# A change to a kernel

A Trainium2 kernel in raw Bass for eight cores. Each change is traced through the code before it is run; then its result is given, and at the end why.

## The inputs

From the reference program:

~~~python
kernel_name = 'mk_seq_postln_d1_jaxref_1024_6d8f92'
def setup_inputs(seed: int = 0):
    np.random.seed(seed)
    _w = jnp.asarray
    def _L0_attn_setup():
        import jax, jax.numpy as jnp
        import numpy as np
        import math
        B, S, DM, H = (4, 4096, 1024, 16)
        HD = DM // H
        key = jax.random.key(seed)
        ks = jax.random.split(key, 5)
        def xavier(k, shape):
            bound = math.sqrt(6.0 / (shape[0] + shape[1]))
            return jax.random.uniform(k, shape, jnp.float32, -bound, bound)
        return {'x': jax.random.normal(ks[0], (B, S, DM), jnp.float32), 'Wq': xavier(ks[1], (DM, DM)), 'Wk': xavier(ks[2], (DM, DM)), 'Wv': xavier(ks[3], (DM, DM)), 'Wfc': xavier(ks[4], (DM, DM))}
    _L0_attn_in = _L0_attn_setup()
    def _L0_ffn_setup():
        import jax, jax.numpy as jnp
        import numpy as np
        B, S, DIM = (4, 4096, 1024)
        BASE_COUPLING = 0.1
        NUM_CYCLES = 3
        def _gelu(x):
            return jax.nn.gelu(x, approximate=False)
        def _coupling_net(h, w1, b1, w2, b2, w3, b3, w4, b4):
            h = _gelu(h @ w1 + b1)
            h = _gelu(h @ w2 + b2)
            h = _gelu(h @ w3 + b3)
            return jax.nn.sigmoid(h @ w4 + b4)
        def _global_net(h, w1, b1, w2, b2, w3, b3):
            h = _gelu(h @ w1 + b1)
            h = _gelu(h @ w2 + b2)
            return jax.nn.sigmoid(h @ w3 + b3)
        def _twist(x):
            o_r, o_i, p_r, p_i = jnp.split(x, 4, axis=-1)
            return jnp.concatenate([p_r, -p_i, -o_r, o_i], axis=-1)
        key = jax.random.key(seed)
        ks = jax.random.split(key, 9)
        d = DIM
        def w(k, fan_in, fan_out):
            return jax.random.normal(k, (fan_in, fan_out), dtype=jnp.float32) / np.sqrt(fan_in).astype(np.float32)
        inp = {'x': jax.random.normal(ks[0], (B, S, d), dtype=jnp.float32)}
        cn_dims = [(d, d), (d, d // 2), (d // 2, d // 4), (d // 4, 1)]
        for i, (a, b) in enumerate(cn_dims):
            inp[f'cn_w{i + 1}'] = w(ks[1 + i], a, b)
            inp[f'cn_b{i + 1}'] = jnp.zeros((b,), dtype=jnp.float32)
        gc_dims = [(d, d // 2), (d // 2, d // 4), (d // 4, 1)]
        for i, (a, b) in enumerate(gc_dims):
            inp[f'gc_w{i + 1}'] = w(ks[5 + i], a, b)
            inp[f'gc_b{i + 1}'] = jnp.zeros((b,), dtype=jnp.float32)
        inp['adaptive_range'] = jnp.full((1,), 0.2, dtype=jnp.float32)
        return inp
    _L0_ffn_in = _L0_ffn_setup()
    _d = {
        "L0_attn_x": _L0_attn_in["x"],
        "L0_attn_Wq": _L0_attn_in["Wq"],
        "L0_attn_Wk": _L0_attn_in["Wk"],
        "L0_attn_Wv": _L0_attn_in["Wv"],
        "L0_attn_Wfc": _L0_attn_in["Wfc"],
        "L0_ffn_cn_w1": _L0_ffn_in["cn_w1"],
        "L0_ffn_cn_b1": _L0_ffn_in["cn_b1"],
        "L0_ffn_cn_w2": _L0_ffn_in["cn_w2"],
        "L0_ffn_cn_b2": _L0_ffn_in["cn_b2"],
        "L0_ffn_cn_w3": _L0_ffn_in["cn_w3"],
        "L0_ffn_cn_b3": _L0_ffn_in["cn_b3"],
        "L0_ffn_cn_w4": _L0_ffn_in["cn_w4"],
        "L0_ffn_cn_b4": _L0_ffn_in["cn_b4"],
        "L0_ffn_gc_w1": _L0_ffn_in["gc_w1"],
        "L0_ffn_gc_b1": _L0_ffn_in["gc_b1"],
        "L0_ffn_gc_w2": _L0_ffn_in["gc_w2"],
        "L0_ffn_gc_b2": _L0_ffn_in["gc_b2"],
        "L0_ffn_gc_w3": _L0_ffn_in["gc_w3"],
        "L0_ffn_gc_b3": _L0_ffn_in["gc_b3"],
        "L0_ffn_adaptive_range": _L0_ffn_in["adaptive_range"],
    }
    _x0 = _d["L0_attn_x"]
    _d["L0_attn_x"] = jax.random.normal(jax.random.fold_in(jax.random.key(seed), 1), (16, 2048, 1024), dtype=_x0.dtype)
    del _x0
    return _d
~~~

## The kernel

This version passes the check below. Parts that the changes do not touch are left out, as marked.

~~~python
import numpy as np
from contextlib import ExitStack
import concourse.bass as bass
import concourse.mybir as mybir
from concourse.bass_utils import run_bass_kernel_spmd
F32 = mybir.dt.float32
BF16 = mybir.dt.bfloat16
AF = mybir.ActivationFunctionType
ALU = mybir.AluOpType
AX = mybir.AxisListType
NCORES = 8
NTOK = 4096
D = 1024
NB = 8
NU = 128
NT = 32
LN_EPS = 1e-5
NEG = -1.0e30
LAG_S = 18
LAG_T = 19
LAG_FC = 23
LAG_X = 25
NSLOT = 151
QKV_ORD = {0: 0, 1: 1, 2: 2, 4: 3, 5: 4, 6: 5, 8: 6, 9: 7, 10: 8, 12: 9, 13: 10, 14: 11}
F_FIRST = {0: 2, 1: 1, 2: 1}
DENSE = []
SLOT_D = [[] for _ in range(NSLOT)]
IDX = {}
def add_dense(kind, a, c, slot=None):
    IDX[(kind, a, c)] = len(DENSE)
    if slot is not None:
        SLOT_D[slot].append(len(DENSE))
    DENSE.append((kind, a, c))
def plan():
    f = 0
    for t in range(NSLOT):
        p, r = t % 16, t // 16
        if t >= LAG_FC and (t - LAG_FC) % 4 == 0 and (t - LAG_FC) // 4 < NT:
            j = (t - LAG_FC) // 4
            add_dense("FC", j, 0, t)
            add_dense("FC", j, 1, t)
        elif r < NB and p in QKV_ORD:
            for ch in (2 * QKV_ORD[p], 2 * QKV_ORD[p] + 1):
                add_dense("VQK"[ch // 8], r, ch % 8, t)
        elif r == NB and p in QKV_ORD:
            for _ in range(F_FIRST[p % 4]):
                add_dense("YZ"[f // 8], 0, f % 8, t)
                f += 1
    for n in range(1, NB):
        for f in range(16):
            add_dense("YZ"[f // 8], n, f % 8)
plan()
N_ATT_DENSE = IDX[("Y", 1, 0)]
EVN, ADDN, BANK, PREV = [], [], [], []
# ... lines 55 to 62 left out
def build_nc():
    nc = bass.Bass("TRN2", target_bir_lowering=False)
    es = ExitStack()
    def din(name, shape):
        return nc.dram_tensor(name, shape, F32, kind="ExternalInput")
    dxT = din("xT", [NB, 128, 4096])
    dxr = din("xr", [NTOK, D])
    dwq, dwk, dwv, dwfc = (din(n, [128, 8192]) for n in ("wq", "wk", "wv", "wfc"))
# ... lines 71 to 81 left out
    dout = nc.dram_tensor("out", [NTOK, D], F32, kind="ExternalOutput")
    sD_ = nc.dram_tensor("s_scr", [NT, 128, D], F32, kind="Internal")
    x1D = nc.dram_tensor("x1_scr", [NT, 128, D], BF16, kind="Internal")
    gD = nc.dram_tensor("g_scr", [NB, 1536], F32, kind="Internal")
    vD = nc.dram_tensor("v_scr", [2, 512, D], BF16, kind="Internal")
    BASE = (nc.sbuf_base + 63) // 64 * 64
    def at(name, cols, dtype, o):
        t = nc.alloc_sbuf_tensor_at(name, [128, cols], dtype, offset=BASE + o)
        assert BASE + o + cols * mybir.dt.size(dtype) <= nc.sbuf_top, name
        return t
    wq = at("wq", 8192, BF16, 0)
    wk = at("wk", 8192, BF16, 16384)
    wv = at("wv", 8192, BF16, 32768)
    wfc = at("wfc", 8192, BF16, 49152)
    xT = [at("xT%d" % i, 4096, BF16, 65536 + 8192 * i) for i in range(2)]
    Qs = at("Qs", 4096, BF16, 81920)
    Ks = at("Ks", 4096, BF16, 90112)
    QX = at("QX", 8192, BF16, 98304)
    KX = at("KX", 8192, BF16, 114688)
    V2 = [at("V2%d" % i, 4160, BF16, 131072 + 8320 * i) for i in range(2)]
    attT = at("attT", 4096, BF16, 164096)
    Pe = [at("Pe%d" % i, 512, BF16, 172288 + 1024 * i) for i in range(3)]
    Pn = [at("Pn%d" % i, 512, BF16, 175360 + 1024 * i) for i in range(2)]
    PT = [at("PT%d" % i, 512, BF16, 177408 + 1024 * i) for i in range(2)]
    ident = at("ident_sb", 128, BF16, 179456)
    nm = at("nm", 12, F32, 179712)
    ls = at("ls", 12, F32, 179776)
    rl = at("rl", 12, F32, 179840)
    xr = [at("xr%d" % i, 1024, F32, 180480 + 4096 * i) for i in range(2)]
# ... lines 111 to 113 left out
    Vs = [at("Vs%d" % i, 1024, BF16, 205056 + 2048 * i) for i in range(2)]
# ... lines 115 to 135 left out
    G = [at("G%d" % i, 1536, F32, 49152 + 6144 * i) for i in range(2)]
# ... lines 137 to 139 left out
    def col(name, cols, dtype):
        t = at(name, cols, dtype, co[0])
        co[0] += (cols * mybir.dt.size(dtype) + 31) // 32 * 32
        return t
# ... lines 144 to 156 left out
    def bank(name):
        return es.enter_context(nc.psum_tensor(name, [128, 512], F32))
    S = [bank("S0"), bank("S1")]
    TB = bank("T")
    AVB = bank("AV")
    XB = bank("X")
    DB = [bank("D0"), bank("D1"), bank("D2")]
# ... lines 164 to 167 left out
    def sem(name):
        return es.enter_context(nc.semaphore(name))
    def sems(name, k):
        return [sem(name + str(i)) for i in range(k)]
    sDN, sS, sT, sAV, sX, sL2, sL3, sL4, sGP = (
        sem(n) for n in ("sDN", "sS", "sT", "sAV", "sX", "sL2", "sL3", "sL4", "sGP"))
    sEXP, sEV, sPT, sAVe, sXe, sHA, sHB, sH2, sH3, sTH, sFA, sGA = (
        sem(n) for n in ("sEXP", "sEV", "sPT", "sAVe", "sXe", "sHA", "sHB", "sH2", "sH3",
                         "sTH", "sFA", "sGA"))
    sNM, sRC, sNORM, sAVo, sADD, sBN, sAG, sXB, sRED, sG, sM, sV, sA, sFN, sCO, sWN, sGC, sMB, sB = (
        sem(n) for n in ("sNM", "sRC", "sNORM", "sAVo", "sADD", "sBN", "sAG", "sXB", "sRED",
                         "sG", "sM", "sV", "sA", "sFN", "sCO", "sWN", "sGC", "sMB", "sB"))
    sRS, sCF, sPAD = sem("sRS"), sem("sCF"), sem("sPAD")
    dXT, dWA, dQK, dVs, dVl = sems("dXT", 2), sems("dWA", 4), sems("dQK", 2), sems("dVs", 2), sems("dVl", 2)
    dXR, dSst, dX1, dX1L = sems("dXR", 2), sems("dSst", 2), sems("dX1", 2), sems("dX1L", 2)
    dSL, dO = sems("dSL", 3), sems("dO", 3)
    dMK, dID, dPK, dW1, dW2, dG, dGs = (sem(n) for n in ("dMK", "dID", "dPK", "dW1", "dW2", "dG", "dGs"))
    B1C, B2C, B3C, GB1, GB2 = 0, 8, 12, 15, 19
    def tensor_program(te):
        def scores(u):
            b, uu = divmod(u, 16)
            if u == 0:
                te.wait_ge(dMK, 32)
            if uu % 8 == 0:
                te.wait_ge(dQK[uu // 8], 64 * (b + 1))
            if u >= 2:
                te.wait_ge(sEXP, u - 1)
            for g in range(4):
                o = (uu // 8) * 4096 + (uu % 8) * 4 + g
                mm = te.matmul(S[u % 2][:, g * 128:(g + 1) * 128],
                               bass.AP(QX, o, [[8192, 72], [32, 128]]),
                               bass.AP(KX, o, [[8192, 72], [32, 128]]),
                               start=True, stop=True)
            mm.then_inc(sS, 1)
        def transposes(u):
            te.wait_ge(sNORM, u + 1)
            if u == 0:
                te.wait_ge(dID, 16)
            else:
                te.wait_ge(sPT, u)
            for g in range(4):
                mm = te.transpose(TBh[:, g * 128:(g + 1) * 128],
                                  Pn[u % 2][:, g * 128:(g + 1) * 128], ident[:, :])
            mm.then_inc(sT, 1)
        def weighted_sum(u):
            b, uu = divmod(u, 16)
            if u == 0:
                te.wait_ge(sPAD, 1)
            if uu == 0:
                te.wait_ge(dVl[b % 2], 256 * (b // 2 + 1))
            te.wait_ge(sPT, u + 1)
            if u >= 1:
                te.wait_ge(sAVe, u)
                te.wait_ge(sAVo, u)
            for g in range(4):
                mm = te.matmul(AVB[:, g * 128:(g + 1) * 128],
                               V2[b % 2][:, (uu * 4 + g) * 64:(uu * 4 + g) * 64 + 128],
                               PT[u % 2][:, g * 128:(g + 1) * 128],
                               start=True, stop=True)
            mm.then_inc(sAV, 1)
        def x1_transposes(j):
            te.wait_ge(sXB, j + 1)
            if j >= 1:
                te.wait_ge(sXe, j)
            for k in range(8):
                mm = te.transpose(XBh[:, k * 128:(k + 1) * 128],
                                  x1b[j % 2][:, k * 128:(k + 1) * 128], ident[:, :])
            mm.then_inc(sX, 1)
        def dense(i):
            kind, a, c = DENSE[i]
            if PREV[i] is not None:
                te.wait_ge(sEV, EVN[PREV[i]])
                if ADDN[PREV[i]]:
                    te.wait_ge(sADD, ADDN[PREV[i]])
            if c == 0:
                if kind == "V":
                    te.wait_ge(dXT[a % 2], 16 * (a // 2 + 1))
                if kind in "VQK" and a == 0:
                    te.wait_ge(dWA["VQK".index(kind)], 16)
                if kind == "FC":
                    if a == 0:
                        te.wait_ge(dWA[3], 16)
                    te.wait_ge(sAVe, 4 * a + 4)
                    te.wait_ge(sAVo, 4 * a + 4)
                if kind == "Y":
                    te.wait_ge(dX1L[a % 2], 64 * (a // 2 + 1))
                    if a == 0:
                        te.wait_ge(dW1, 16)
                if kind == "Z" and a == 0:
                    te.wait_ge(sWN, 1)
            out = DB[BANK[i]][:, :]
            for k in range(8):
                if kind == "V":
                    l = xT[a % 2][:, k * 512 + (c // 2) * 128: k * 512 + (c // 2) * 128 + 128]
                    r = wv[:, k * 1024 + (c % 2) * 512: k * 1024 + (c % 2) * 512 + 512]
                elif kind == "FC":
                    l = attT[:, (a % 4) * 1024 + k * 128: (a % 4) * 1024 + k * 128 + 128]
                    r = wfc[:, k * 1024 + c * 512: k * 1024 + c * 512 + 512]
                else:
                    if kind == "Z" and k < 4:
                        l = w1n[:, k * 1024 + c * 128: k * 1024 + c * 128 + 128]
# ... lines 269 to 273 left out
                mm = te.matmul(out, l, r, start=(k == 0), stop=(k == 7))
            mm.then_inc(sDN, 1)
        def layer2(q, ks):
            n, c = divmod(q, 3)
            if ks[0] == 0:
                if q == 0:
                    te.wait_ge(sEXP, NU)
                    te.wait_ge(sPT, NU)
                    te.wait_ge(sAVe, NU)
                    te.wait_ge(sAVo, NU)
                    te.wait_ge(dW2, 96)
                else:
# ... lines 286 to 299 left out
        def layer3(q):
            if q == 0:
                te.wait_ge(sXe, NT)
                te.wait_ge(sEV, EVN[N_ATT_DENSE - 1])
                te.wait_ge(sADD, 2 * NT)
            else:
# ... lines 306 to 312 left out
        def layer4(q):
            te.wait_ge(sH3, 2 * q + 2)
            for k in range(2):
                mm = te.matmul(XB[:, :], w4[:, k * 128:(k + 1) * 128], h3[:, k * 512:(k + 1) * 512],
                               start=(k == 0), stop=(k == 1))
            mm.then_inc(sL4, 1)
        def global1():
            te.wait_ge(sGC, 1)
            te.wait_ge(sH2, 4)
            for m in range(4):
                for k in range(8):
                    mm = te.matmul(S[0][:, m * 2: m * 2 + 2], gw1[:, k * 512 + m * 128: k * 512 + m * 128 + 128],
                                   gc[:, k * 2: k * 2 + 2], start=(k == 0), stop=(k == 7))
            mm.then_inc(sGP, 1)
        def global2():
            te.wait_ge(sGA, 1)
            for m in range(2):
                for k in range(4):
                    mm = te.matmul(S[1][:, m * 2: m * 2 + 2], gw2[:, k * 256 + m * 128: k * 256 + m * 128 + 128],
                                   gh1[:, k * 2: k * 2 + 2], start=(k == 0), stop=(k == 3))
            mm.then_inc(sGP, 1)
        def global3():
            te.wait_ge(sGA, 2)
            for k in range(2):
                mm = te.matmul(TB[:, 0:2], gw3[:, k * 128:(k + 1) * 128], gh2[:, k * 2: k * 2 + 2],
                               start=(k == 0), stop=(k == 1))
            mm.then_inc(sGP, 1)
# ... lines 340 to 416 left out
            if n > 0:
                for i in f[5:6]:
                    dense(i)
    def scalar_program(a):
        def exps(u):
            a.wait_ge(sNM, u + 1)
            if u >= 3:
                a.wait_ge(sNORM, u - 2)
            for g in range(4):
                j = (u % 3) * 4 + g
                ins = a.activation(Pe[u % 3][:, g * 128:(g + 1) * 128], S[u % 2][:, g * 128:(g + 1) * 128],
                                   AF.Exp, bias=nm[:, j:j + 1], scale=1.0, accum_out=ls[:, j:j + 1])
            ins.then_inc(sEXP, 1)
        def evict(i):
            kind, b, c = DENSE[i]
            src = DB[BANK[i]][:, :]
            a.wait_ge(sDN, i + 1)
            if kind == "V":
                v = 4 * b + c // 2
                if v >= 2:
                    a.wait_ge(dVs[v % 2], 16 * (v // 2))
                a.activation(Vs[v % 2][:, (c % 2) * 512: (c % 2) * 512 + 512], src, AF.Copy).then_inc(sEV, 1)
            elif kind == "Q":
                if c == 0 and b >= 1:
                    a.wait_ge(dQK[1], 64 * b)
                a.activation(Qs[:, c * 512:(c + 1) * 512], src, AF.Copy, scale=0.125).then_inc(sEV, 1)
            elif kind == "K":
                a.activation(Ks[:, c * 512:(c + 1) * 512], src, AF.Copy).then_inc(sEV, 1)
            else:
                if b == 0 and kind == "Z":
                    a.wait_ge(dQK[1], 64 * NB)
                if b == 1:
                    a.wait_ge(sS, NU)
                if b >= 2:
                    a.wait_ge(sA, 16 * (b - 1))
                dst = (yY if kind == "Y" else zZ)[b % 2]
                a.activation(dst[:, c * 512:(c + 1) * 512], src, AF.Copy).then_inc(sEV, 1)
        def evict_pt(u):
            a.wait_ge(sT, u + 1)
            if u >= 2:
                a.wait_ge(sAV, u - 1)
            a.activation(PT[u % 2][:, :], TBh[:, 0:512], AF.Copy).then_inc(sPT, 1)
        def evict_even(u):
            j = u // 4
            a.wait_ge(sAV, u + 1)
            if u % 4 == 0 and j >= 4:
                a.wait_ge(sDN, IDX[("FC", j - 4, 1)] + 1)
            a.activation(bass.AP(attT, (j % 4) * 1024 + (u % 4) * 32, [[4096, 64], [8, 4], [128, 8], [1, 8]]),
                         bass.AP(AVB, 0, [[512, 64], [128, 4], [16, 8], [1, 8]]), AF.Copy).then_inc(sAVe, 1)
        def evict_x1(j):
            a.wait_ge(sX, j + 1)
            if j >= 2:
                a.wait_ge(sRED, j - 1)
                a.wait_ge(dX1[j % 2], 16 * (j // 2))
            a.activation(x1T[j % 2][:, :], XBh[:, :], AF.Copy).then_inc(sXe, 1)
        def gelu_first(n, k):
            q = 3 * n
            a.wait_ge(sEV, EVN[IDX[("Y", n, k)]])
            if q >= 2:
                a.wait_ge(sL2, q - 1)
            else:
                a.wait_ge(sAV, NU)
            a.activation(h1[q % 2][:, k * 512:(k + 1) * 512], yY[n % 2][:, k * 512:(k + 1) * 512],
                         AF.Gelu, bias=pk[:, B1C + k:B1C + k + 1]).then_inc(sHA, 1)
        def gelu_next(q, k):
            n, c = divmod(q, 3)
            u = 16 * n + 8 * (c - 1) + k
            a.wait_ge(sA, u + 1)
            if q >= 2:
                a.wait_ge(sL2, q - 1)
            src = A1[k] if c == 1 else tmp[k % 4]
            a.activation(h1[q % 2][:, k * 512:(k + 1) * 512], src[:, :], AF.Gelu, bias=pk[:, B1C + k:B1C + k + 1]).then_inc(sHB, 1)
        def gelu2(q):
            a.wait_ge(sL2, q + 1)
            if q >= 1:
                a.wait_ge(sL3, q)
            for m in range(4):
                a.activation(h2[:, m * 512:(m + 1) * 512], L2B[m][:, :], AF.Gelu,
                             bias=pk[:, B2C + m:B2C + m + 1]).then_inc(sH2, 1)
        def gelu3(q):
            a.wait_ge(sL3, q + 1)
            if q >= 1:
                a.wait_ge(sL4, q)
            for m in range(2):
                a.activation(h3[:, m * 512:(m + 1) * 512], L3B[m][:, :], AF.Gelu,
                             bias=pk[:, B3C + m:B3C + m + 1]).then_inc(sH3, 1)
        def tanh(q):
            a.wait_ge(sL4, q + 1)
            if q >= 1:
                a.wait_ge(sG, q)
            if q == 0:
                a.wait_ge(sCO, 1)
            a.activation(th[:, :], XB[:, :], AF.Tanh, bias=cc[:, 0:1], scale=0.5).then_inc(sTH, 1)
        def final_a(j):
            n, i = divmod(j, 4)
            cf = coef[n % 2]
            a.wait_ge(sCF, n + 1)
            a.wait_ge(dSL[j % 3], 16 * (j // 3 + 1))
            if j >= 3:
                a.wait_ge(dO[j % 3], 32 * (j // 3))
            a.activation(oT[j % 3][:, 0:512], sL[j % 3][:, 0:512], AF.Identity,
                         bias=cf[:, 12 + i:13 + i], scale=cf[:, i:i + 1])
            a.activation(oT[j % 3][:, 512:1024], sL[j % 3][:, 512:1024], AF.Identity,
                         bias=cf[:, 16 + i:17 + i], scale=cf[:, i:i + 1]).then_inc(sFA, 1)
        def gelu_global(out, src, w, colbase):
            for m in range(w):
                ins = a.activation(out[:, m * 2:m * 2 + 2], src[:, m * 2:m * 2 + 2], AF.Gelu,
                                   bias=pk[:, colbase + m:colbase + m + 1])
            ins.then_inc(sGA, 1)
        for t in range(NSLOT):
            u, ut = t - LAG_S, t - LAG_T
# ... lines 528 to 546 left out
        for n in range(NB):
# ... lines 548 to 559 left out
            else:
# ... lines 561 to 570 left out
                a.wait_ge(sGP, 3)
                a.activation(gth[:, :], TB[:, 0:2], AF.Tanh, bias=cc[:, 1:2], scale=0.5).then_inc(sGA, 1)
                f = f[4:]
            gelu_next(q + 1, 0)
# ... lines 575 to 651 left out
    def vector_program(v):
        def negmax(u):
            v.wait_ge(sS, u + 1)
            if u >= 3:
                v.wait_ge(sEXP, u - 2)
            j = (u % 3) * 4
            v.tensor_reduce(nm[:, j:j + 4], S[u % 2][:, :].rearrange("p (g t) -> p g t", g=4),
                            AX.X, ALU.max, negate=True).then_inc(sNM, 1)
        def normalise(u):
            j = (u % 3) * 4
            v.wait_ge(sEXP, u + 1)
            v.reciprocal(rl[:, j:j + 4], ls[:, j:j + 4]).then_inc(sRC, 1)
            v.wait_ge(sRC, u + 1)
            if u >= 2:
                v.wait_ge(sT, u - 1)
            v.tensor_tensor(Pn[u % 2][:, :].rearrange("p (g t) -> p g t", g=4),
                            Pe[u % 3][:, :].rearrange("p (g t) -> p g t", g=4),
                            bass.AP(rl, j, [[12, 128], [1, 4], [0, 128]]), ALU.mult).then_inc(sNORM, 1)
        def evict_odd(u):
            j = u // 4
            v.wait_ge(sAVe, u + 1)
            if u % 4 == 0 and j >= 4:
                v.wait_ge(sDN, IDX[("FC", j - 4, 1)] + 1)
            v.tensor_copy(bass.AP(attT, 64 * 4096 + (j % 4) * 1024 + (u % 4) * 32,
                                  [[4096, 64], [8, 4], [128, 8], [1, 8]]),
                          bass.AP(AVB, 8, [[512, 64], [128, 4], [16, 8], [1, 8]])).then_inc(sAVo, 1)
        def residual(i):
            _, j, h = DENSE[i]
            v.wait_ge(sDN, i + 1)
            if h == 0:
                v.wait_ge(dXR[j % 2], 16 * (j // 2 + 1))
                if j >= 2:
                    v.wait_ge(dSst[j % 2], 16 * (j // 2))
            v.tensor_tensor(sT_[j % 2][:, h * 512:(h + 1) * 512], DB[BANK[i]][:, :],
                            xr[j % 2][:, h * 512:(h + 1) * 512], ALU.add).then_inc(sADD, 1)
        def statistics(j):
            for h in range(2):
                v.wait_ge(sADD, 2 * j + 1 + h)
                v.bn_stats(st[:, j * 12 + h * 6: j * 12 + h * 6 + 6],
                           sT_[j % 2][:, h * 512:(h + 1) * 512]).then_inc(sBN, 1)
            v.wait_ge(sBN, 2 * j + 2)
            v.bn_aggr(ag[:, j * 2:j * 2 + 2], st[:, j * 12:j * 12 + 12]).then_inc(sAG, 1)
        def x1_bf(j):
            v.wait_ge(sRS, j + 1)
            if j >= 2:
                v.wait_ge(sX, j - 1)
            v.tensor_scalar(x1b[j % 2][:, :], sT_[j % 2][:, :], ag[:, j * 2:j * 2 + 1], rs[:, j:j + 1],
                            ALU.subtract, ALU.mult).then_inc(sXB, 1)
        def token_sum(j):
            v.wait_ge(sXe, j + 1)
            v.tensor_reduce(red[:, j * 8:j * 8 + 8], x1T[j % 2][:, :].rearrange("p (k t) -> p k t", k=8),
                            AX.X, ALU.add).then_inc(sRED, 1)
        def coupling(q):
            n, c = divmod(q, 3)
            v.wait_ge(sTH, q + 1)
            if n >= 2 and c == 0:
                v.wait_ge(dGs, 16 * (n - 1))
            v.tensor_scalar(G[n % 2][:, c * 512:(c + 1) * 512], th[:, :], cc[:, 3:4],
                            cc[:, 4 + n // 4:5 + n // 4], ALU.mult, ALU.add).then_inc(sG, 1)
        def cycle_two(n):
            g1 = G[n % 2][:, 0:512]
            y, z = yY[n % 2], zZ[n % 2]
            v.wait_ge(sG, 3 * n + 1)
            v.wait_ge(sEV, EVN[IDX[("Z", n, 7)]])
            if n >= 1:
                v.wait_ge(sHB, 16 * n)
# ... lines 718 to 758 left out
        def final_v(j):
            n, i = divmod(j, 4)
            cf = coef[n % 2]
            v.wait_ge(sFA, j + 1)
            o, s = oT[j % 3], sL[j % 3]
            v.scalar_tensor_tensor(o[:, 0:512], s[:, 512:1024], cf[:, 4 + i:5 + i], o[:, 0:512],
                                   ALU.mult, ALU.add)
            v.scalar_tensor_tensor(o[:, 512:1024], s[:, 0:512], cf[:, 8 + i:9 + i], o[:, 512:1024],
                                   ALU.mult, ALU.add).then_inc(sFN, 1)
# ... lines 768 to 770 left out
        v.tensor_scalar(cc[:, 2:3], pk[:, 22:23], 0.7, None, ALU.mult)
        v.tensor_scalar(cc[:, 3:4], pk[:, 22:23], 0.3, None, ALU.mult).then_inc(sCO, 1)
        for t in range(NSLOT):
            u, ut = t - LAG_S, t - LAG_T
            fc = SLOT_D[t] if (SLOT_D[t] and DENSE[SLOT_D[t][0]][0] == "FC") else []
            if 0 <= u < NU:
                negmax(u)
            for i in fc[:1]:
                residual(i)
            if 0 <= u < NU:
                normalise(u)
            if 0 <= ut < NU:
                evict_odd(ut)
            for i in fc[1:]:
                residual(i)
            if fc:
                statistics(DENSE[fc[0]][1])
            jx = t - LAG_FC - 1
            if jx >= 0 and jx % 4 == 0 and jx // 4 < NT:
                x1_bf(jx // 4)
            jr = t - LAG_X - 1
            if jr >= 0 and jr % 4 == 0 and jr // 4 < NT:
                token_sum(jr // 4)
            if t == 126:
                v.wait_ge(dW1, 16)
                v.wait_ge(sDN, IDX[("Q", NB - 1, 7)] + 1)
                v.tensor_scalar(w1n[:, :], w1[:, 4096:8192], -1.0, None, ALU.mult).then_inc(sWN, 1)
        v.wait_ge(sRED, NT)
        v.tensor_reduce(gsum[:, :], bass.AP(red, 0, [[NT * 8, 128], [128, 2], [1, 8], [8, 16]]),
                        AX.X, ALU.add).then_inc(sRED, 1)
        v.wait_ge(sRED, NT + 1)
        v.tensor_scalar(bass.AP(gc, 0, [[16, 128], [1, 2], [2, 8]]),
                        bass.AP(gsum, 0, [[16, 128], [8, 2], [1, 8]]),
                        1.0 / 2048.0, None, ALU.mult).then_inc(sGC, 1)
        v.wait_ge(sGA, 3)
        v.wait_ge(sCO, 1)
# ... lines 807 to 819 left out
                final_v(j)
        for i in range(4):
            final_v(4 * (NB - 1) + i)
    def gpsimd_program(g):
        def load_x(b):
            if b >= 2:
                g.wait_ge(sDN, IDX[("K", b - 2, 7)] + 1)
            g.dma_start(xT[b % 2][:, :], dxT.ap()[b]).then_inc(dXT[b % 2], 16)
        def rstd(j):
            g.wait_ge(sAG, j + 1)
            g.tensor_scalar(vt[:, 0:1], ag[:, j * 2 + 1:j * 2 + 2], LN_EPS, None, ALU.add)
            g.drain()
            g.tensor_tensor(rs[:, j:j + 1], vt[:, 0:1], mhalf[:, 0:1], ALU.pow).then_inc(sRS, 1)
        def coefficients(n):
# ... lines 834 to 836 left out
            def w(i):
                return ctmp[:, 4 * i:4 * i + 4]
            def stc(o):
                return bass.AP(st, 48 * n + o, [[NT * 12, 128], [12, 4]])
            def agc(o):
                return bass.AP(ag, 8 * n + o, [[NT * 2, 128], [2, 4]])
# ... lines 843 to 894 left out
            g.drain()
            g.tensor_tensor(w(30), w(28), w(25), ALU.add)
            g.tensor_tensor(cf[:, 16:20], w(29), w(25), ALU.subtract)
            g.drain()
            g.tensor_scalar(cf[:, 12:16], w(30), -1.0, None, ALU.mult).then_inc(sCF, 1)
        load_x(0)
        g.dma_start(wv[:, :], dwv.ap()).then_inc(dWA[0], 16)
        g.dma_start(wq[:, :], dwq.ap()).then_inc(dWA[1], 16)
        g.dma_start(wk[:, :], dwk.ap()).then_inc(dWA[2], 16)
        load_x(1)
        g.dma_start(QX[64:72, :], dmu.ap()).then_inc(dMK, 16)
        g.dma_start(KX[64:72, :], dmw.ap()).then_inc(dMK, 16)
        g.dma_start(ident[:, :], did.ap()).then_inc(dID, 16)
        g.dma_start(wfc[:, :], dwfc.ap()).then_inc(dWA[3], 16)
        g.memset(mhalf[:, :], -0.5)
        g.memset(V2[0][:, 4096:4160], 0.0)
        g.memset(V2[1][:, 4096:4160], 0.0).then_inc(sPAD, 1)
        g.drain()
        for t in range(NSLOT):
            if t % 16 == 0 and 2 <= t // 16 + 1 < NB:
                load_x(t // 16 + 1)
            if t == 118:
                g.wait_ge(sDN, IDX[("V", NB - 1, 7)] + 1)
                g.dma_start(w1[:, :], dw1.ap()).then_inc(dW1, 16)
            if t == 127:
                g.wait_ge(sDN, IDX[("K", NB - 1, 7)] + 1)
                g.dma_start(w2[:, :], dw2.ap()).then_inc(dW2, 16)
                g.dma_start(w3[:, :], dw3.ap()).then_inc(dW2, 16)
                g.dma_start(w4[:, :], dw4.ap()).then_inc(dW2, 16)
                g.dma_start(gw1[:, :], dgw1.ap()).then_inc(dW2, 16)
                g.dma_start(gw2[:, :], dgw2.ap()).then_inc(dW2, 16)
                g.dma_start(gw3[:, :], dgw3.ap()).then_inc(dW2, 16)
            jf = t - LAG_FC
            if jf >= 0 and jf % 4 == 0 and jf // 4 < NT:
# ... lines 929 to 931 left out
    def sync_program(s):
        def load_xr(j):
            if j >= 2:
                s.wait_ge(sADD, 2 * j - 2)
            s.dma_start(xr[j % 2][:, :], dxr.ap()[j * 128:(j + 1) * 128, :]).then_inc(dXR[j % 2], 16)
        def store_v(v):
            b, tt = divmod(v, 4)
            s.wait_ge(sEV, EVN[IDX[("V", b, 2 * tt + 1)]])
            if b >= 2 and tt == 0:
                s.wait_ge(dVl[b % 2], 256 * (b // 2))
            row = (b % 2) * 512 + (tt % 2) * 256 + (tt // 2) * 32
            s.dma_start(bass.AP(vD, row * D, [[64 * D, 4], [D, 32], [1, D]]), Vs[v % 2][:, :]
                        ).then_inc(dVs[v % 2], 16)
        def gather_v(b):
            s.wait_ge(dVs[0], 32 * (b + 1))
            s.wait_ge(dVs[1], 32 * (b + 1))
            if b >= 2:
                s.wait_ge(sAV, 16 * (b - 1))
            for h in range(16):
                s.dma_start(bass.AP(V2[b % 2], h * 8 * 4160, [[4160, 8], [64, 64], [1, 64]]),
                            bass.AP(vD, (b % 2) * 512 * D + h * 64, [[64 * D, 8], [D, 64], [1, 64]])
                            ).then_inc(dVl[b % 2], 16)
        def shuffle(src, dst, b, half):
            for par in range(2):
                s.dma_start(bass.AP(dst, half * 4096 + par * 256, [[8192, 64], [512, 8], [1, 256]]),
                            bass.AP(src, par * 64 * 4096 + half * 256, [[4096, 64], [512, 8], [1, 256]])
                            ).then_inc(dQK[half], 16)
        def load_x1(n):
            b = IDX[("Z", n - 2, 7)] if n >= 2 else IDX[("K", 6 + n, 7)]
            s.wait_ge(sDN, b + 1)
            s.wait_ge(dX1[0], 32 * (n + 1))
            s.wait_ge(dX1[1], 32 * (n + 1))
            for i in range(4):
                s.dma_start(bass.AP(xT[n % 2], i * 128, [[4096, 128], [512, 8], [1, 128]]),
                            bass.AP(x1D, (4 * n + i) * 128 * D, [[D, 128], [128, 8], [1, 128]])
                            ).then_inc(dX1L[n % 2], 16)
        def load_s(j):
            if j >= 3:
                s.wait_ge(sFN, j - 2)
            else:
                s.wait_ge(sXB, NT)
                s.wait_ge(dSst[0], 16 * (NT // 2))
                s.wait_ge(dSst[1], 16 * (NT // 2))
            s.dma_start(sL[j % 3][:, :], sD_.ap()[j]).then_inc(dSL[j % 3], 16)
        def store_out(j):
            s.wait_ge(sFN, j + 1)
            s.dma_start(dout.ap()[j * 128:(j + 1) * 128, 768:1024], oT[j % 3][:, 0:256]).then_inc(dO[j % 3], 16)
            s.dma_start(dout.ap()[j * 128:(j + 1) * 128, 0:768], oT[j % 3][:, 256:1024]).then_inc(dO[j % 3], 16)
        def gather_g(n):
            s.wait_ge(sG, 3 * n + 3)
            if n >= 2:
                s.wait_ge(sCF, n - 1)
            s.dma_start(gD.ap()[n:n + 1, :], G[n % 2][0:1, :]).then_inc(dGs, 16)
            s.wait_ge(dGs, 16 * (n + 1))
            s.dma_start(gcol[n % 2][:, :], bass.AP(gD, n * 1536, [[1, 128], [128, 12]]),
                        allow_slow_non_contiguous=True).then_inc(dG, 16)
        s.dma_start(pk[:, :], dpk.ap()).then_inc(dPK, 16)
        load_xr(0)
        load_xr(1)
        for t in range(NSLOT):
            p, b = t % 16, t // 16
            if b < NB and p in (1, 2, 4, 5):
                store_v(4 * b + (1, 2, 4, 5).index(p))
            if b < NB and p == 6:
                gather_v(b)
            if 1 <= b <= NB and p == 2:
                s.wait_ge(sS, 16 * (b - 1))
                shuffle(Qs, QX, b - 1, 1)
                shuffle(Ks, KX, b - 1, 1)
            if b < NB and p == 10:
                s.wait_ge(sEV, EVN[IDX[("Q", b, 7)]])
                if b >= 1:
                    s.wait_ge(sS, 16 * (b - 1) + 8)
                shuffle(Qs, QX, b, 0)
            if b < NB and p == 15:
                s.wait_ge(sEV, EVN[IDX[("K", b, 7)]])
                shuffle(Ks, KX, b, 0)
            jf = t - LAG_FC - 1
            if jf >= 0 and jf % 4 == 0 and jf // 4 < NT:
                j = jf // 4
                s.wait_ge(sADD, 2 * j + 2)
                s.dma_start(sD_.ap()[j], sT_[j % 2][:, :]).then_inc(dSst[j % 2], 16)
                if j + 2 < NT:
                    load_xr(j + 2)
            jx = t - LAG_X - 1
            if jx >= 0 and jx % 4 == 0 and jx // 4 < NT:
                j = jx // 4
                s.wait_ge(sXe, j + 1)
                s.dma_start(x1D.ap()[j], x1T[j % 2][:, :]).then_inc(dX1[j % 2], 16)
            if t == 113:
                load_x1(0)
# ... lines 1023 to 1051 left out
        def _(te):
            tensor_program(te)
        @block.scalar
        def _(a):
            scalar_program(a)
        @block.vector
        def _(v):
            vector_program(v)
        @block.gpsimd
        def _(g):
            gpsimd_program(g)
        @block.sync
        def _(s):
            sync_program(s)
    es.close()
    return nc
PERM = np.concatenate([np.arange(768, 1024), np.arange(0, 768)])
def kernel(**inputs):
    def f(name):
        return np.asarray(inputs[name], dtype=np.float32)
    def kmajor(w):
        k, n = w.shape
        return np.ascontiguousarray(w.reshape(k // 128, 128, n).transpose(1, 0, 2).reshape(128, -1))
    x = f("L0_attn_x")
    assert x.shape == (16, 2048, 1024)
    pk = np.zeros((128, 24), np.float32)
    pk[:, 0:8] = f("L0_ffn_cn_b1").reshape(8, 128).T
    pk[:, 8:12] = f("L0_ffn_cn_b2").reshape(4, 128).T
    pk[:, 12:14] = f("L0_ffn_cn_b3").reshape(2, 128).T
    pk[:, 14] = f("L0_ffn_cn_b4")[0]
    pk[:, 15:19] = f("L0_ffn_gc_b1").reshape(4, 128).T
    pk[:, 19:21] = f("L0_ffn_gc_b2").reshape(2, 128).T
    pk[:, 21] = f("L0_ffn_gc_b3")[0]
    pk[:, 22] = f("L0_ffn_adaptive_range")[0]
    same = np.arange(8)[:, None] == (np.arange(8192) % 256 // 32)[None, :]
    com = {
        "wq": kmajor(f("L0_attn_Wq").T), "wk": kmajor(f("L0_attn_Wk").T),
        "wv": kmajor(f("L0_attn_Wv").T), "wfc": kmajor(f("L0_attn_Wfc").T[:, PERM]),
        "w1": kmajor(f("L0_ffn_cn_w1")[PERM]), "w2": kmajor(f("L0_ffn_cn_w2")),
        "w3": kmajor(f("L0_ffn_cn_w3")), "w4": kmajor(np.repeat(f("L0_ffn_cn_w4"), 128, axis=1)),
        "gw1": kmajor(f("L0_ffn_gc_w1")[PERM]), "gw2": kmajor(f("L0_ffn_gc_w2")),
        "gw3": kmajor(np.repeat(f("L0_ffn_gc_w3"), 128, axis=1)),
        "pk": pk,
        "mu": same.astype(np.float32),
# ... lines 1096 to 1099 left out
    in_maps = []
    for c in range(NCORES):
        xc = x[2 * c: 2 * c + 2].reshape(NTOK, D)
        m = dict(com)
        m["xr"] = np.ascontiguousarray(xc[:, PERM])
        m["xT"] = np.ascontiguousarray(
            xc.reshape(NB, 2, 32, 8, 8, 128).transpose(0, 5, 4, 1, 3, 2).reshape(NB, 128, 4096))
        in_maps.append(m)
    res = run_bass_kernel_spmd(nc, in_maps, core_ids=list(range(NCORES)))
    out = np.empty((16, 2048, 1024), dtype=np.float32)
    for c in range(NCORES):
        out[2 * c: 2 * c + 2] = res.results[c]["out"].reshape(2, 2048, 1024)
    return out
~~~

## The check

Each version is built for the chip and then run in the instruction-level simulator with its race detector on. The run must end, and the outputs must be finite and agree with the reference within bounds. A version can fail by a data race, a semaphore race, a deadlock, NaN or inf, wrong values, a read of memory that it has not written, or a refusal by the build. The simulator fills memory that was never written with NaN and refuses most reads of bytes that still belong to an earlier tile. The race detector takes semaphore waits and drains, with what follows from them, as order. Queue order serves between TensorE's matmuls and transposes, except in the row-tile case below; on another engine it does not order a compute instruction's write after an earlier compute instruction's read, whatever the distance. It also counts as data races, when nothing orders them, two engines on one PSUM bank and 32-partition quadrant, reads included; two matmuls from different row tiles of one tiling mode into one bank and quadrant; and two Pool instructions in which different Q7 cores both read or both write the same 16 partitions, the cores being counted from each operand's start partition. A wait on an engine's compute instruction covers its earlier compute instructions. Most reads of SBUF or PSUM bytes last written under another tensor's name are refused, padding included.

## Change 1, to the kernel above

~~~diff
--- before.py
+++ after.py
@@ -16,7 +16,7 @@
 NT = 32
 LN_EPS = 1e-5
 NEG = -1.0e30
-LAG_S = 18
+LAG_S = 17
 LAG_T = 19
 LAG_FC = 23
 LAG_X = 25
@@ -41,7 +41,7 @@
             add_dense("FC", j, 1, t)
         elif r < NB and p in QKV_ORD:
             for ch in (2 * QKV_ORD[p], 2 * QKV_ORD[p] + 1):
-                add_dense("VQK"[ch // 8], r, ch % 8, t)
+                add_dense(("QKV" if r == 0 else "VQK")[ch // 8], r, ch % 8, t)
         elif r == NB and p in QKV_ORD:
             for _ in range(F_FIRST[p % 4]):
                 add_dense("YZ"[f // 8], 0, f % 8, t)
@@ -100,8 +100,8 @@
     KX = at("KX", 8192, BF16, 114688)
     V2 = [at("V2%d" % i, 4160, BF16, 131072 + 8320 * i) for i in range(2)]
     attT = at("attT", 4096, BF16, 164096)
-    Pe = [at("Pe%d" % i, 512, BF16, 172288 + 1024 * i) for i in range(3)]
-    Pn = [at("Pn%d" % i, 512, BF16, 175360 + 1024 * i) for i in range(2)]
+    Pe = [at("Pe%d" % i, 512, BF16, 172288 + 1024 * i) for i in range(2)]
+    Pn = [at("Pn%d" % i, 512, BF16, 174336 + 1024 * i) for i in range(3)]
     PT = [at("PT%d" % i, 512, BF16, 177408 + 1024 * i) for i in range(2)]
     ident = at("ident_sb", 128, BF16, 179456)
     nm = at("nm", 12, F32, 179712)
@@ -178,7 +178,8 @@
         sem(n) for n in ("sNM", "sRC", "sNORM", "sAVo", "sADD", "sBN", "sAG", "sXB", "sRED",
                          "sG", "sM", "sV", "sA", "sFN", "sCO", "sWN", "sGC", "sMB", "sB"))
     sRS, sCF, sPAD = sem("sRS"), sem("sCF"), sem("sPAD")
-    dXT, dWA, dQK, dVs, dVl = sems("dXT", 2), sems("dWA", 4), sems("dQK", 2), sems("dVs", 2), sems("dVl", 2)
+    dXT, dWQ, dWK, dWV, dWF = sems("dXT", 2), sems("dWQ", 4), sems("dWK", 4), sems("dWV", 2), sem("dWF")
+    dQK, dVs, dVl = sems("dQK", 2), sems("dVs", 2), sems("dVl", 2)
     dXR, dSst, dX1, dX1L = sems("dXR", 2), sems("dSst", 2), sems("dX1", 2), sems("dX1L", 2)
     dSL, dO = sems("dSL", 3), sems("dO", 3)
     dMK, dID, dPK, dW1, dW2, dG, dGs = (sem(n) for n in ("dMK", "dID", "dPK", "dW1", "dW2", "dG", "dGs"))
@@ -189,14 +190,14 @@
             if u == 0:
                 te.wait_ge(dMK, 32)
             if uu % 8 == 0:
-                te.wait_ge(dQK[uu // 8], 64 * (b + 1))
+                te.wait_ge(dQK[uu // 8], (96, 64)[uu // 8] * (b + 1))
             if u >= 2:
                 te.wait_ge(sEXP, u - 1)
             for g in range(4):
-                o = (uu // 8) * 4096 + (uu % 8) * 4 + g
+                o = uu * 512 + g
                 mm = te.matmul(S[u % 2][:, g * 128:(g + 1) * 128],
-                               bass.AP(QX, o, [[8192, 72], [32, 128]]),
-                               bass.AP(KX, o, [[8192, 72], [32, 128]]),
+                               bass.AP(QX, o, [[8192, 72], [4, 128]]),
+                               bass.AP(KX, o, [[8192, 72], [4, 128]]),
                                start=True, stop=True)
             mm.then_inc(sS, 1)
         def transposes(u):
@@ -207,7 +208,7 @@
                 te.wait_ge(sPT, u)
             for g in range(4):
                 mm = te.transpose(TBh[:, g * 128:(g + 1) * 128],
-                                  Pn[u % 2][:, g * 128:(g + 1) * 128], ident[:, :])
+                                  Pn[u % 3][:, g * 128:(g + 1) * 128], ident[:, :])
             mm.then_inc(sT, 1)
         def weighted_sum(u):
             b, uu = divmod(u, 16)
@@ -240,13 +241,11 @@
                 if ADDN[PREV[i]]:
                     te.wait_ge(sADD, ADDN[PREV[i]])
             if c == 0:
-                if kind == "V":
+                if kind == ("Q" if a == 0 else "V"):
                     te.wait_ge(dXT[a % 2], 16 * (a // 2 + 1))
-                if kind in "VQK" and a == 0:
-                    te.wait_ge(dWA["VQK".index(kind)], 16)
                 if kind == "FC":
                     if a == 0:
-                        te.wait_ge(dWA[3], 16)
+                        te.wait_ge(dWF, 16)
                     te.wait_ge(sAVe, 4 * a + 4)
                     te.wait_ge(sAVo, 4 * a + 4)
                 if kind == "Y":
@@ -255,6 +254,10 @@
                         te.wait_ge(dW1, 16)
                 if kind == "Z" and a == 0:
                     te.wait_ge(sWN, 1)
+            if a == 0 and kind in "QK" and c % 2 == 0:
+                te.wait_ge((dWQ if kind == "Q" else dWK)[c // 2], 16)
+            if a == 0 and kind == "V" and c < 2:
+                te.wait_ge(dWV[c], 16)
             out = DB[BANK[i]][:, :]
             for k in range(8):
                 if kind == "V":
@@ -420,11 +423,11 @@
     def scalar_program(a):
         def exps(u):
             a.wait_ge(sNM, u + 1)
-            if u >= 3:
-                a.wait_ge(sNORM, u - 2)
+            if u >= 2:
+                a.wait_ge(sNORM, u - 1)
             for g in range(4):
                 j = (u % 3) * 4 + g
-                ins = a.activation(Pe[u % 3][:, g * 128:(g + 1) * 128], S[u % 2][:, g * 128:(g + 1) * 128],
+                ins = a.activation(Pe[u % 2][:, g * 128:(g + 1) * 128], S[u % 2][:, g * 128:(g + 1) * 128],
                                    AF.Exp, bias=nm[:, j:j + 1], scale=1.0, accum_out=ls[:, j:j + 1])
             ins.then_inc(sEXP, 1)
         def evict(i):
@@ -434,14 +437,16 @@
             if kind == "V":
                 v = 4 * b + c // 2
                 if v >= 2:
-                    a.wait_ge(dVs[v % 2], 16 * (v // 2))
+                    a.wait_ge(dVs[v % 2], 64 * (v // 2))
                 a.activation(Vs[v % 2][:, (c % 2) * 512: (c % 2) * 512 + 512], src, AF.Copy).then_inc(sEV, 1)
             elif kind == "Q":
                 if c == 0 and b >= 1:
                     a.wait_ge(dQK[1], 64 * b)
-                a.activation(Qs[:, c * 512:(c + 1) * 512], src, AF.Copy, scale=0.125).then_inc(sEV, 1)
+                a.activation(bass.AP(Qs, c * 32, [[4096, 128], [256, 16], [1, 32]]),
+                             src.rearrange("p (u t) -> p u t", u=16), AF.Copy, scale=0.125).then_inc(sEV, 1)
             elif kind == "K":
-                a.activation(Ks[:, c * 512:(c + 1) * 512], src, AF.Copy).then_inc(sEV, 1)
+                a.activation(bass.AP(Ks, c * 32, [[4096, 128], [256, 16], [1, 32]]),
+                             src.rearrange("p (u t) -> p u t", u=16), AF.Copy).then_inc(sEV, 1)
             else:
                 if b == 0 and kind == "Z":
                     a.wait_ge(dQK[1], 64 * NB)
@@ -462,7 +467,7 @@
             if u % 4 == 0 and j >= 4:
                 a.wait_ge(sDN, IDX[("FC", j - 4, 1)] + 1)
             a.activation(bass.AP(attT, (j % 4) * 1024 + (u % 4) * 32, [[4096, 64], [8, 4], [128, 8], [1, 8]]),
-                         bass.AP(AVB, 0, [[512, 64], [128, 4], [16, 8], [1, 8]]), AF.Copy).then_inc(sAVe, 1)
+                         bass.AP(AVB, 0, [[512, 64], [128, 4], [8, 8], [1, 8]]), AF.Copy).then_inc(sAVe, 1)
         def evict_x1(j):
             a.wait_ge(sX, j + 1)
             if j >= 2:
@@ -662,10 +667,10 @@
             v.wait_ge(sEXP, u + 1)
             v.reciprocal(rl[:, j:j + 4], ls[:, j:j + 4]).then_inc(sRC, 1)
             v.wait_ge(sRC, u + 1)
-            if u >= 2:
-                v.wait_ge(sT, u - 1)
-            v.tensor_tensor(Pn[u % 2][:, :].rearrange("p (g t) -> p g t", g=4),
-                            Pe[u % 3][:, :].rearrange("p (g t) -> p g t", g=4),
+            if u >= 3:
+                v.wait_ge(sT, u - 2)
+            v.tensor_tensor(Pn[u % 3][:, :].rearrange("p (g t) -> p g t", g=4),
+                            Pe[u % 2][:, :].rearrange("p (g t) -> p g t", g=4),
                             bass.AP(rl, j, [[12, 128], [1, 4], [0, 128]]), ALU.mult).then_inc(sNORM, 1)
         def evict_odd(u):
             j = u // 4
@@ -674,7 +679,7 @@
                 v.wait_ge(sDN, IDX[("FC", j - 4, 1)] + 1)
             v.tensor_copy(bass.AP(attT, 64 * 4096 + (j % 4) * 1024 + (u % 4) * 32,
                                   [[4096, 64], [8, 4], [128, 8], [1, 8]]),
-                          bass.AP(AVB, 8, [[512, 64], [128, 4], [16, 8], [1, 8]])).then_inc(sAVo, 1)
+                          bass.AP(AVB, 64, [[512, 64], [128, 4], [8, 8], [1, 8]])).then_inc(sAVo, 1)
         def residual(i):
             _, j, h = DENSE[i]
             v.wait_ge(sDN, i + 1)
@@ -777,8 +782,8 @@
                 negmax(u)
             for i in fc[:1]:
                 residual(i)
-            if 0 <= u < NU:
-                normalise(u)
+            if 0 <= u - 1 < NU:
+                normalise(u - 1)
             if 0 <= ut < NU:
                 evict_odd(ut)
             for i in fc[1:]:
@@ -898,18 +903,25 @@
             g.drain()
             g.tensor_scalar(cf[:, 12:16], w(30), -1.0, None, ALU.mult).then_inc(sCF, 1)
         load_x(0)
-        g.dma_start(wv[:, :], dwv.ap()).then_inc(dWA[0], 16)
-        g.dma_start(wq[:, :], dwq.ap()).then_inc(dWA[1], 16)
-        g.dma_start(wk[:, :], dwk.ap()).then_inc(dWA[2], 16)
+        def load_columns(dst, src, c0, n, sm):
+            g.dma_start(bass.AP(dst, c0, [[8192, 128], [1024, 8], [1, n]]),
+                        bass.AP(src, c0, [[8192, 128], [1024, 8], [1, n]])).then_inc(sm, 16)
+        for c in range(4):
+            load_columns(wq, dwq, c * 256, 256, dWQ[c])
+        for c in range(4):
+            load_columns(wk, dwk, c * 256, 256, dWK[c])
+        for c in range(2):
+            load_columns(wv, dwv, c * 512, 512, dWV[c])
         load_x(1)
         g.dma_start(QX[64:72, :], dmu.ap()).then_inc(dMK, 16)
         g.dma_start(KX[64:72, :], dmw.ap()).then_inc(dMK, 16)
         g.dma_start(ident[:, :], did.ap()).then_inc(dID, 16)
-        g.dma_start(wfc[:, :], dwfc.ap()).then_inc(dWA[3], 16)
         g.memset(mhalf[:, :], -0.5)
         g.memset(V2[0][:, 4096:4160], 0.0)
         g.memset(V2[1][:, 4096:4160], 0.0).then_inc(sPAD, 1)
         g.drain()
+        g.wait_ge(sDN, IDX[("V", 0, 3)] + 1)
+        g.dma_start(wfc[:, :], dwfc.ap()).then_inc(dWF, 16)
         for t in range(NSLOT):
             if t % 16 == 0 and 2 <= t // 16 + 1 < NB:
                 load_x(t // 16 + 1)
@@ -939,22 +951,24 @@
             s.wait_ge(sEV, EVN[IDX[("V", b, 2 * tt + 1)]])
             if b >= 2 and tt == 0:
                 s.wait_ge(dVl[b % 2], 256 * (b // 2))
-            row = (b % 2) * 512 + (tt % 2) * 256 + (tt // 2) * 32
-            s.dma_start(bass.AP(vD, row * D, [[64 * D, 4], [D, 32], [1, D]]), Vs[v % 2][:, :]
-                        ).then_inc(dVs[v % 2], 16)
+            for i in range(4):
+                row = (b % 2) * 512 + (tt * 4 + i) * 4
+                s.dma_start(bass.AP(vD, row * D, [[64 * D, 8], [D, 4], [1, D]]),
+                            Vs[v % 2][i * 32:(i + 1) * 32, :]).then_inc(dVs[v % 2], 16)
         def gather_v(b):
-            s.wait_ge(dVs[0], 32 * (b + 1))
-            s.wait_ge(dVs[1], 32 * (b + 1))
+            s.wait_ge(dVs[0], 128 * (b + 1))
+            s.wait_ge(dVs[1], 128 * (b + 1))
             if b >= 2:
                 s.wait_ge(sAV, 16 * (b - 1))
             for h in range(16):
                 s.dma_start(bass.AP(V2[b % 2], h * 8 * 4160, [[4160, 8], [64, 64], [1, 64]]),
-                            bass.AP(vD, (b % 2) * 512 * D + h * 64, [[64 * D, 8], [D, 64], [1, 64]])
+                            bass.AP(vD, (b % 2) * 512 * D + (2 * (h % 8) + h // 8) * 64, [[64 * D, 8], [D, 64], [1, 64]])
                             ).then_inc(dVl[b % 2], 16)
-        def shuffle(src, dst, b, half):
+        def shuffle(src, dst, half, c0=0, nc_=8):
             for par in range(2):
-                s.dma_start(bass.AP(dst, half * 4096 + par * 256, [[8192, 64], [512, 8], [1, 256]]),
-                            bass.AP(src, par * 64 * 4096 + half * 256, [[4096, 64], [512, 8], [1, 256]])
+                s.dma_start(bass.AP(dst, half * 4096 + par * 256 + c0 * 32, [[8192, 64], [512, 8], [1, nc_ * 32]]),
+                            bass.AP(src, par * 64 * 4096 + half * 2048 + c0 * 32,
+                                    [[4096, 64], [256, 8], [1, nc_ * 32]])
                             ).then_inc(dQK[half], 16)
         def load_x1(n):
             b = IDX[("Z", n - 2, 7)] if n >= 2 else IDX[("K", 6 + n, 7)]
@@ -990,22 +1004,40 @@
         load_xr(1)
         for t in range(NSLOT):
             p, b = t % 16, t // 16
-            if b < NB and p in (1, 2, 4, 5):
+            if t == 6:
+                s.wait_ge(sEV, EVN[IDX[("Q", 0, 7)]])
+                shuffle(Qs, QX, 0)
+                shuffle(Qs, QX, 1)
+            if t == 10:
+                s.wait_ge(sEV, EVN[IDX[("K", 0, 7)]])
+                shuffle(Ks, KX, 0, 0, 4)
+                shuffle(Ks, KX, 0, 4, 4)
+                shuffle(Ks, KX, 1)
+            if t in (12, 13, 14, 15):
+                store_v(t - 12)
+            if t == 15:
+                gather_v(0)
+            if 1 <= b < NB and p in (1, 2, 4, 5):
                 store_v(4 * b + (1, 2, 4, 5).index(p))
-            if b < NB and p == 6:
+            if 1 <= b < NB and p == 6:
                 gather_v(b)
-            if 1 <= b <= NB and p == 2:
+            if 2 <= b <= NB and p == 2:
                 s.wait_ge(sS, 16 * (b - 1))
-                shuffle(Qs, QX, b - 1, 1)
-                shuffle(Ks, KX, b - 1, 1)
-            if b < NB and p == 10:
+                shuffle(Qs, QX, 1)
+                shuffle(Ks, KX, 1)
+            if 1 <= b < NB and p == 10:
                 s.wait_ge(sEV, EVN[IDX[("Q", b, 7)]])
                 if b >= 1:
                     s.wait_ge(sS, 16 * (b - 1) + 8)
-                shuffle(Qs, QX, b, 0)
-            if b < NB and p == 15:
+                shuffle(Qs, QX, 0)
+            if 1 <= b < NB and p == 13:
+                s.wait_ge(sEV, EVN[IDX[("K", b, 3)]])
+                if b >= 1:
+                    s.wait_ge(sS, 16 * (b - 1) + 8)
+                shuffle(Ks, KX, 0, 0, 4)
+            if 1 <= b < NB and p == 15:
                 s.wait_ge(sEV, EVN[IDX[("K", b, 7)]])
-                shuffle(Ks, KX, b, 0)
+                shuffle(Ks, KX, 0, 4, 4)
             jf = t - LAG_FC - 1
             if jf >= 0 and jf % 4 == 0 and jf // 4 < NT:
                 j = jf // 4
@@ -1083,7 +1115,7 @@
     pk[:, 19:21] = f("L0_ffn_gc_b2").reshape(2, 128).T
     pk[:, 21] = f("L0_ffn_gc_b3")[0]
     pk[:, 22] = f("L0_ffn_adaptive_range")[0]
-    same = np.arange(8)[:, None] == (np.arange(8192) % 256 // 32)[None, :]
+    same = np.arange(8)[:, None] == (np.arange(8192) % 32 // 4)[None, :]
     com = {
         "wq": kmajor(f("L0_attn_Wq").T), "wk": kmajor(f("L0_attn_Wk").T),
         "wv": kmajor(f("L0_attn_Wv").T), "wfc": kmajor(f("L0_attn_Wfc").T[:, PERM]),
@@ -1103,7 +1135,7 @@
         m = dict(com)
         m["xr"] = np.ascontiguousarray(xc[:, PERM])
         m["xT"] = np.ascontiguousarray(
-            xc.reshape(NB, 2, 32, 8, 8, 128).transpose(0, 5, 4, 1, 3, 2).reshape(NB, 128, 4096))
+            xc.reshape(NB, 16, 4, 8, 8, 128).transpose(0, 5, 4, 1, 3, 2).reshape(NB, 128, 4096))
         in_maps.append(m)
     res = run_bass_kernel_spmd(nc, in_maps, core_ids=list(range(NCORES)))
     out = np.empty((16, 2048, 1024), dtype=np.float32)
~~~

### Trace

1. The hunks, in diff order.
 - `LAG_S` 18 to 17: scores, exps and negmax run one slot earlier.
 - `plan`: round 0 emits Q, K, V; later rounds stay V, Q, K.
 - `Pe` becomes two buffers, `Pn` three.
 - Semaphores: `dWA` is replaced by `dWQ`, `dWK`, `dWV`, `dWF`.
 - `scores`: `dQK[0]` threshold is 96 per round; QX/KX offsets are `uu * 512 + g`, step 4.
 - `transposes`: `Pn[u % 3]`.
 - `dense`: weight waits per column block; the xT wait moves to Q in round 0.
 - `exps`: `Pe[u % 2]`, waiting sNORM at u - 1.
 - `evict`: dVs threshold 64; strided writes to Qs and Ks.
 - `evict_even`/`evict_odd`: AVB columns regrouped.
 - `normalise`: one slot after negmax, sT at u - 2.
 - `gpsimd_program`: split weight loads; wfc loaded after V(0,3).
 - `store_v`, `gather_v`, `shuffle`, the sync loop, the mask `same` and host `xT`: new token layout.

2. Layout. The host transpose gives column u*32 + s*4 + g for token u*32 + g*8 + s. Eviction puts chunk c at Qs column u*256 + c*32 + s*4 + g. `shuffle` puts it at uu*512 + par*256 + c*32 + s*4 + g. `scores` with offset g and step 4 yields row i = (par*8 + c)*8 + s. The mask row is `% 32 // 4` = s, so equal s is kept, as before. `gather_v` puts head 2*(h%8) + h//8 = 2c + par at partitions h*8 + s. These agree. `evict_even` reads columns 0..63 (par 0) and `evict_odd` starts at 64 (par 1), each as c, s. These agree too.

3. V through DRAM. `store_v` writes row (tt*4+i)*4 + s*64 + g, from partitions i*32 + s*4 + g. `gather_v` reads row s*64 + (uu*4+g). Four DMAs of 16 make 64 per store and 128 per round on each parity. `a.wait_ge(dVs[v % 2], 64 * (v // 2))` at v = 2 asks 64, at v = 31 asks 960: exact counts.

4. dQK counts. Half 0 in round 0: Q gives 2*16, two K pieces give 64, so 96. Half 1 gives 64. Both match for b = 0, and likewise for b = 7: 768 and 512. Does the next round overwrite Qs while half 0 is read? Q(b,0) is evicted in slot 16b+5. The scalar loop lines are left out, so where exps falls against it is not printed. The printed `dQK[1]` wait covers half 1. Whether half 0 is ordered stays unsettled here.

5. The ring changes. Pe ends at 172288 + 2048 = 174336, where Pn starts; three Pn end at 177408, where PT starts. `exps(u)` rewrites Pe[u%2] after sNORM u-1, which is normalise(u-2): the right reader. `normalise(u)` rewrites Pn[u%3] after sT u-2, which is transposes(u-3). ls and rl are mod 3: exps(u) has seen normalise(u-2), hence u-3, and `v.wait_ge(sEXP, u + 1)` passes that on to the reciprocal. Closed. In the vector loop, slot u+17 runs negmax(u), then normalise(u-1); exps(u) needs only sNM u+1 and normalise(u-2). No cycle appears there.

6. Weight loads. Q chunk c reads wq columns of c*128; chunks 0 and 1 lie in block 0 of 256, with the wait at c even on `dWQ[c // 2]`. K is the same. V uses column half c % 2, and waits at c = 0 and c = 1. TensorE's later rounds follow those waits in its program. wfc waits `dWF` at FC(0,0). Each load casts F32 to BF16 on the GpSimd queue, the one the Trainium skill's DMA page requires for a cast.

7. Who else relied on the old V, Q, K order of round 0? Two waits use K as the last reader of xT: `load_x` and `load_x1`. `load_x1(n)` uses K(6+n,7), rounds 6 and 7, where K is still last. `load_x` has `g.wait_ge(sDN, IDX[("K", b - 2, 7)] + 1)`.

 For b = 2 that names round 0. Indices in round 0 are now Q 0..7, K 8..15, V 16..23. The wait therefore asks sDN >= 16. The DMA then writes all of `xT[0]`.

 Which matmuls read xT[0] after sDN 16? V(0,0..7), through `xT[a % 2][:, k * 512 + (c // 2) * 128 ...]`. Before the change, K(0,7) was index 23, after all readers.

8. Does another line in GpSimd order them? The only new one is `g.wait_ge(sDN, IDX[("V", 0, 3)] + 1)`, asking sDN >= 20, ahead of the wfc load. It covers V(0,0) to V(0,3), that is column blocks 0 and 1 of each k. V(0,4..7) read blocks 2 and 3 of xT[0] and carry sDN to 21..24.

 Next in the loop: t = 0 gives t//16+1 = 1, so no load; t = 1..15 skip, as the first `jf` work is at t = 23 and the w1 and w2 loads are at 118 and 127. At t = 16, `load_x(2)` runs with its wait already met. The wfc DMA ahead of it on the queue imposes no wait; the Trainium skill's DMA page says DMAs through one engine are not ordered, and the wfc DMA carries no link to the matmuls of V(0,4..7) in any case. The drain precedes both and concerns GpSimd work only.

 So the write of xT[0] needs only sDN >= 20, while V(0,4..7) still read xT[0] on TensorE. Nothing orders the DMA after those reads.

9. Can the reads be ordered first by some other path? V(0,4..7) wait for bank evictions through sEV/PREV, on TensorE itself. GpSimd waits on nothing from them before load_x(2). Its next wait, for K(1,7) at load_x(3), comes later. The left-out lines of `gpsimd_program` lie in `coefficients` and in the `jf` branch (t >= 23), so none stands between. For b >= 3 the K index is last in its round again, so only b = 2 is exposed.

10. Remaining places, briefly. Sync in round 0: t = 6 waits Q(0,7), t = 10 waits K(0,7), t = 12..15 the V pieces, all produced without needing later sync work; evict of V(0,4) waits store 0, already issued. In round b, the K pieces at p = 13 and 15 read Ks chunks 0..3 and 4..7 after their evictions; KX half 0 waits `sS, 16 * (b - 1) + 8`. Nothing worse shows.

11. Weighing. The build should accept the new patterns, and the layouts agree. The certain fault is load_x(2) against V(0,4..7) on xT[0]: an unordered DMA write and TensorE reads, present whatever the timing and early in the run. Half 0 of Qs is only unsettled. If the DMA lands quickly it would also spoil V values, but the race should be reported first. Forecast: a data race.

Verdict before the run: it fails with a data race (chance of passing: 4 in 100).

### Result

The version failed with a data race.

~~~text
RaceCondition: Single-core race (core 0)
WRITE(xT0_47) without proper synchronization with prior op READ(xT0_47) which is PE instruction #169, but this WRITE is only synchronized with PE instructions through #160. The current op is SDMA packets on SWDGE queue 0 (qPoolDynamic) engines 0,1,2,3,4,5,6,7,8,9,10,11,12,13,14,15 (#16 on engine 0).
Prior Instruction I-335 :  PE Matmult out=[dt.float32@D0_set:[[512, 128], [1, 512]]] in=[dt.bfloat16@wv_45_set+512:[[8192, 128], [1, 512]], dt.bfloat16@xT0_47_set+256:[[4096, 128], [1, 128]]] start_tensor_calc=True stop_tensor_calc=False tile_size=(128, 128) tile_position=(0, 0) 
Current Instruction I-14454 :  PL DMACopy out=[dt.bfloat16@xT0_47_set:[[4096, 128], [1, 4096]]] in=[dt.float32@xT_set+1048576:[[4096, 128], [1, 4096]]] queue=qPoolDynamic mode=Copy oob_is_err=True cce_op=AluOpType.bypass single_packet=False ant_dge_precooked=False  update:S[dXT0]+=16
~~~

## Trying a fix

Steps 7 to 9 found it: I-14454 is `load_x(2)` writing `xT[0]`; I-335, PE #169, is a V(0,4..7) matmul reading token block 2. Ordering reaches only PE #160. The repair must wait for V(0,7), round 0's new last reader; later rounds still end in K.

~~~diff
--- before.py
+++ after.py
@@ -829,5 +829,5 @@
         def load_x(b):
             if b >= 2:
-                g.wait_ge(sDN, IDX[("K", b - 2, 7)] + 1)
+                g.wait_ge(sDN, IDX[("V" if b == 2 else "K", b - 2, 7)] + 1)
             g.dma_start(xT[b % 2][:, :], dxT.ap()[b]).then_inc(dXT[b % 2], 16)
         def rstd(j):
~~~

For b = 2 the wait becomes sDN >= 24, after all round 0 matmuls, so every read of `xT[0]` precedes the DMA. V(0,7) needs only loads and stores already issued, so no cycle arises. Half 0 of Qs looks closed too, if exps(16(b-1)) runs before Q(b,0) is evicted: it follows the scores that waited `dQK[0]`. The left-out engine loops and buffers that share addresses remain the risk of a hidden second fault. Chance of passing: 85 in 100.

The patched version passed the check.

The passing run confirms that the wait on V(0,7) closes the race on `xT[0]` and that the check finds no second fault behind it; the patched version was not run on a chip. The patch cures the fault and gives up no part of the change: it holds `load_x(2)` back only until the last round 0 read. The pass also bears out the forecast's hedged reading of Qs half 0, which rested on left-out lines.

## Why change 1 failed

The rule that decides the case comes from the code and the message: a wait for a count covers only the groups up to that count, so sDN 20 does not cover later reads. In the first kernel the same line was safe, because K(0,7) was index 23, the last reader. A chip is exposed too, because engines run independently and only semaphores order them (the Trainium skill's architecture page). Whether the DMA would land early enough to spoil V was not run; the wfc load queued ahead may hide it.

The trace in hindsight. The forecast was right, by the real cause. Steps 7 and 8 decided it, and they hold.

Step 9 says "Its next wait, for K(1,7) at load_x(3), comes later". That rests on left-out lines: the `jf` branch first runs at t = 23, before `load_x(3)` at t = 32, and its body is not printed. It does not affect the race, since t = 16 comes earlier.

Step 4 left half 0 of Qs open because the scalar loop is left out. The patched version keeps those lines and passes, so the check finds no fault there; the same holds for the layout and ring changes.

To carry over. When a change reorders the groups that read a shared buffer, recheck each wait that names one group as the last reader before the buffer is rewritten. Count the index it now yields for the affected round.
